# A change to a kernel

A Trainium2 kernel in raw Bass. Each change is traced through the code before it is run; then its result is given, and at the end why.

## The inputs

From the reference program:

~~~python
kernel_name = 'mk_prb_d1_jaxref_r8_8d8976'
~~~

The reference program's inputs, by name, type and shape:

~~~text
L0_attn_x: float32 [16, 256, 128]
L0_attn_Wq: float32 [1024, 128]
L0_attn_Wk: float32 [1024, 128]
L0_attn_Wv: float32 [1024, 128]
L0_attn_Wa: float32 [1024, 128]
L0_attn_ba: float32 [1024]
L0_attn_Wb: float32 [16, 128]
L0_attn_bb: float32 [16]
L0_attn_Wg: float32 [16, 128]
L0_attn_bg: float32 [16]
L0_attn_WaR: float32 [1024, 128]
L0_attn_baR: float32 [1024]
L0_attn_Wo: float32 [128, 1024]
L0_attn_ln_w: float32 [128]
L0_attn_ln_b: float32 [128]
L0_ffn_w1_w: float32 [512, 128]
L0_ffn_w1_s: float32 [512]
L0_ffn_w2_w: float32 [512, 128]
L0_ffn_w2_s: float32 [512]
L0_ffn_h1_w: float32 [512, 512]
L0_ffn_h1_s: float32 [512]
L0_ffn_h2_w: float32 [512, 512]
L0_ffn_h2_s: float32 [512]
L0_ffn_w3_w: float32 [128, 512]
L0_ffn_w3_s: float32 [128]
~~~

## The kernel

This version passes the check below. Parts that the changes do not touch are left out, as marked.

~~~python
import math
from contextlib import ExitStack
import numpy as np
import concourse.bass as bass
from concourse import mybir
F32 = mybir.dt.float32
I32 = mybir.dt.int32
ALU = mybir.AluOpType
ACT = mybir.ActivationFunctionType
AX = mybir.AxisListType
P = 128
B, T, DM = 16, 256, 128
H, DH = 16, 64
DI = H * DH
HID = 512
NBLK = B * T // P
QD = H // 4
NQ = B * QD
LAST = NQ - 1
C = 64
NCH = T // C
SUB = 32
MID = SUB // 2 - 1
BASE = 16
NM = 2 * NCH * 2
RING = 4
EPS = 1e-5
NORM_MIN2 = 1e-24
NORM_SHIFT = 20
EXP_MAX = 180.0
FFN_TOK = 512
GROUPS = B * T // FFN_TOK
LANE_STEPS = 2 * (BASE - 1) + 1
OPS = 6
LANE_W = BASE * SUB
LANE_RUN = LANE_W - BASE
WCOLS = 5 * 256
KF_S, QF_S, KP_S, KF_R, QF_R = range(5)
M_ID, M_BD, M_TRI, M_Z0, M_Z1 = 0, 128, 256, 448, 480
NCONST = 512
SEMAPHORES = {
# ... lines 42 to 60 left out
    "e_rel": "decays from the anchor", "e_k": "decays to the anchor", "e_full": "decays from the chunk's begin, and of the chunk",
    "kdiag": "K^ of the own half", "kfar": "K^ of the first half for the second",
    "kk": "k's operands", "kp": "k's operands of the predictions", "qq": "q's operands", "kf": "k against the state", "ea1": "one over S's gate", "kfull": "operands against the state",
    "kend": "k decayed to the chunk's end", "kT_ps": "turned in PSUM (2)", "kT_sb": "turned in SBUF (2)",
    "pr_ps": "products in PSUM (6 a quad)", "pr_sb": "masked in SBUF (6 a quad)", "n_sb": "N times beta or gamma (2 a quad)",
    "n_out": "N's diagonal blocks in DRAM (8 DMAs a quad)", "n_in": "one block a lane (2 DMAs)",
# ... lines 67 to 89 left out
def delta_rule_layer(nc, x, win, woT, wbg_in, bbg_in, nb_in, lnw, lnb,
                     w1T, w2T, h1T, h2T, w3T, s1, s2, sh1, sh2, s3, consts, out):
    ctx = ExitStack()
    with ctx:
        def sb(name, cols, dt=F32, rows=P):
            return ctx.enter_context(nc.sbuf_tensor(name, [rows, cols], dt))
        bank = [ctx.enter_context(nc.psum_tensor(f"bank{i}", [P, 512], F32)) for i in range(8)]
        s = {name: ctx.enter_context(nc.semaphore(name)) for name in SEMAPHORES}
# ... lines 98 to 107 left out
        def v3(ap, a):
            return ap.rearrange("p (a c) -> p a c", a=a)
        def v4(ap, a, b):
            return ap.rearrange("p (a b c) -> p a b c", a=a, b=b)
        block = ctx.enter_context(nc.Block())
        with ExitStack() as pa:
            def sa(name, cols):
                return pa.enter_context(nc.sbuf_tensor(name, [P, cols], F32))
# ... lines 116 to 132 left out
        with ExitStack() as pb:
            def sbb(name, cols, rows=P):
                return pb.enter_context(nc.sbuf_tensor(name, [rows, cols], F32))
            def ring(name, n, cols):
                return [sbb(f"{name}{i}", cols) for i in range(n)]
# ... lines 138 to 148 left out
            erel = sbb("erel", 4 * T)
            ek = sbb("ek", 4 * T + 2 * T + NM)
            efull = sbb("efull", 4 * (T - C))
            Kt = sbb("Kt", NM * 96)
            kend = sbb("kend", 4 * (T - C))
            kq = sbb("kq", 5 * 2 * T)
            KQF = ring("KQF", RING, 5 * 2 * (T - C))
# ... lines 156 to 158 left out
            AS = ring("AS", 3, NCH * 2 * 3 * C)
            AR = ring("AR", 3, NCH * 2 * 2 * C)
# ... lines 161 to 164 left out
            XF = sbb("XF", NM * C)
# ... lines 166 to 177 left out
        n_dram = nc.dram_tensor("n_dram", (2, 4, NM, SUB, SUB), F32).ap()
        x_dram = nc.dram_tensor("x_dram", (2, 4, NM, SUB, SUB), F32).ap()
        PA0, PA1, PR0, PR1, IV, SB, RB, OB = bank
        hd = [slice(h * DH, (h + 1) * DH) for h in range(2)]
        def kqf(n, kind, p, c):
            o = (kind * 2 + p) * (T - C) + (c - 1) * C
            return KQF[n % RING][:, o:o + C]
        def prod(n, y, c, p, kind):
            o = ((c * 2 + p) * (3 - y) + kind) * C
            return (AS, AR)[y][n % 3][:, o:o + C]
        def zf(n, y, c, p):
            m = y * 2 * NCH + c * 2 + p
            return Zf[n % 2][:, m * C:(m + 1) * C]
        def pc(t, p):
            return t[:, p * DH:(p + 1) * DH]
        def on(n):
            return 0 <= n <= LAST
        def need(eng, name, value):
            if value > 0:
                eng.wait_ge(s[name], value)
        @block.sync
        def _(sp):
# ... lines 200 to 217 left out
            def load_weights(n):
                need(sp, "v_ps", n)
                sp.dma_start(wt[:, :], win[(n // B) * P:(n // B + 1) * P, :]).then_inc(s["w_loaded"], 16)
            def load_wo(n):
                need(sp, "out_ps", n)
                sp.dma_start(v3(wo[:, :], 2), woT[(n // B) * 2 * P:(n // B + 1) * 2 * P, :].rearrange("(p r) m -> r p m", p=2)).then_inc(s["wo_loaded"], 16)
# ... lines 224 to 240 left out
            def blocks_out(n, y):
                need(sp, "n_sb", 2 * n + y + 1)
                if y == 0:
                    need(sp, "n_in", (n - 1) * 2 * 16)
                for e in range(4):
                    quad, cols = slice(e * SUB, (e + 1) * SUB), slice(e % 2 * SUB, (e % 2 + 1) * SUB)
                    src = (AS, AR)[y][n % 3][quad, :].rearrange("p (m k t) -> p m k t", m=2 * NCH, t=C)[:, :, 0, cols]
                    sp.dma_start(n_dram[n % 2, e, y * 2 * NCH:(y + 1) * 2 * NCH].rearrange("m s t -> s m t"), src).then_inc(s["n_out"], 16)
            def lanes_in(n):
                need(sp, "n_out", (n + 1) * 8 * 16)
                need(sp, "lane_step", n * LANE_STEPS)
                half_lanes = 4 * NM
                for j in range(2):
                    run = slice(j * (LANE_W + BASE), j * (LANE_W + BASE) + LANE_RUN)
                    sp.dma_start(lane_n[j * half_lanes:(j + 1) * half_lanes, 0:LANE_RUN],
                                 n_dram[n % 2].rearrange("e m s t -> (e m) (s t)")[:, run]).then_inc(s["n_in"], 16)
            def store(n):
                b = n % B
                need(sp, "acc_add", n + 1)
                sp.dma_start(out[b * T:(b + 1) * T, :].rearrange("(n p) m -> p n m", p=P), v3(acc[:, b * T:(b + 1) * T], 2)).then_inc(s["stored"], 16)
            def body(k):
                if on(k + 1):
                    lanes_out(k + 1)
                if on(k + 2):
                    blocks_out(k + 2, 0)
                    blocks_out(k + 2, 1)
                    lanes_in(k + 2)
                if on(k + 4) and (k + 4) % B == 0:
                    load_weights(k + 4)
                if on(k) and k % B == 0:
                    load_wo(k)
                if on(k - 1) and k - 1 >= (QD - 1) * B:
                    store(k - 1)
# ... lines 274 to 278 left out
        def _(pe):
# ... lines 280 to 329 left out
            def xh(n):
                return xhT[:, (n % B) * T:(n % B + 1) * T]
            def wcol(kind, p):
                return wt[:, kind * 256 + p * P:kind * 256 + (p + 1) * P]
            def project_kq(n):
                need(pe, "w_loaded", (n // B + 1) * 16)
                need(pe, "kT_sb", 2 * (n - 1))
                need(pe, "kn", n)
                need(pe, "vt_sb", n)
                for p in range(2):
                    ins = pe.matmul(PA0[:, p * T:(p + 1) * T], wcol(1, p), xh(n), start=True, stop=True)
                ins.then_inc(s["k_ps"], 1)
                for p in range(2):
                    ins = pe.matmul(PA1[:, p * T:(p + 1) * T], wcol(0, p), xh(n), start=True, stop=True)
                ins.then_inc(s["q_ps"], 1)
            def project_a(n):
                need(pe, "q_sb", n + 1)
                for p in range(2):
                    ins = pe.matmul(PA1[:, p * T:(p + 1) * T], wcol(2, p), xh(n), start=True, stop=True)
                ins.then_inc(s["a_ps"], 1)
            def norms(n):
                need(pe, "k_sq", n + 1)
                need(pe, "er_sb", n + 1)
                pe.matmul(PA1[:, :], cst[:, M_BD:M_BD + P], ksq[:, :], start=True, stop=True).then_inc(s["n2_ps"], 1)
            def project_r(n):
                need(pe, "ea_sb", n + 1)
                for p in range(2):
                    ins = pe.matmul(PA1[:, p * T:(p + 1) * T], wcol(3, p), xh(n), start=True, stop=True)
                ins.then_inc(s["r_ps"], 1)
            def project_v(n):
                need(pe, "n2_cl", n + 1)
                for c in range(NCH):
                    for h in range(2):
                        ins = pe.matmul(PA1[hd[h], c * P:(c + 1) * P], xh(n)[:, c * C:(c + 1) * C], wt[:, 4 * 256 + h * P:4 * 256 + (h + 1) * P],
                                        start=True, stop=True)
                ins.then_inc(s["v_ps"], 1)
            def turn_kend(n):
                need(pe, "kend", n + 1)
                need(pe, "kn", min(n + 2, NQ))
                need(pe, "vt_sb", min(n + 2, NQ))
                for y in range(2):
                    for m in range(6):
                        for h in range(2):
                            ins = pe.matmul((PA0, PA1)[y][hd[h], m * DH:(m + 1) * DH], kend[hd[h], (y * 6 + m) * C:(y * 6 + m + 1) * C],
                                            ident[hd[h], hd[h]], start=True, stop=True)
                    ins.then_inc(s["kT_ps"], 1)
            def products(n, g):
                y, chunks = (0, (g,)) if g < NCH else (1, (2 * (g - NCH), 2 * (g - NCH) + 1))
                kinds, kq_first = (3, 0) if y == 0 else (2, 3)
                dst = (PR0, PR1)[g % 2]
                need(pe, "kp", n + 1)
                need(pe, "qq", n + 1)
                need(pe, "kdiag", n + 1)
                need(pe, "kfar", n + 1)
                need(pe, "pr_sb", OPS * n + g - 1)
                for ci, c in enumerate(chunks):
                    for p in range(2):
                        m = (y * 2 + p) * NCH + c
                        o = (ci * 2 + p) * kinds * C
                        for i in range(2):
                            for h in range(2):
                                rhs = v3(kq[hd[h], :], 5)[:, kq_first:kq_first + kinds, p * T + c * C + i * SUB:p * T + c * C + (i + 1) * SUB]
                                ins = pe.matmul(v3(dst[hd[h], o:o + kinds * C], kinds)[:, :, i * SUB:(i + 1) * SUB],
                                                Kt[hd[h], m * 96 + i * SUB:m * 96 + i * SUB + C], rhs, start=True, stop=True)
                ins.then_inc(s["pr_ps"], 1)
            def level0_nx(n):
# ... lines 396 to 399 left out
                for y in range(2):
                    for c in range(NCH):
                        for p in range(2):
                            m = y * 2 * NCH + c * 2 + p
                            for h in range(2):
                                ins = pe.matmul(IV[hd[h], m * SUB:(m + 1) * SUB], prod(n, y, c, p, 0)[hd[h], :],
                                                v4(XF[hd[h], :], NM, 2)[:, m, :, 0:BASE], start=True, stop=True)
                ins.then_inc(s["nx0"], 1)
            def level0_zd(n):
                need(pe, "p0_sb", n + 1)
                need(pe, "zt", n + 1)
                for m in range(NM):
                    for h in range(2):
                        ins = pe.matmul(IV[hd[h], m * SUB:(m + 1) * SUB], P0[hd[h], m * C:(m + 1) * C],
                                        v4(Zf[n % 2][hd[h], :], NM, 2)[:, m, :, BASE:], start=True, stop=True)
                ins.then_inc(s["zd0"], 1)
            def level1_nx(n):
                need(pe, "xc", n + 1)
                for y in range(2):
                    for c in range(NCH):
                        for p in range(2):
                            m = y * 2 * NCH + c * 2 + p
                            for h in range(2):
                                r, t = slice(h * C, h * C + SUB), slice(h * C + SUB, (h + 1) * C)
                                ins = pe.matmul(IV[t, m * SUB:(m + 1) * SUB], prod(n, y, c, p, 0)[r, SUB:C], Xc[r, m * SUB:(m + 1) * SUB],
                                                start=True, stop=True)
                ins.then_inc(s["nx1"], 1)
            def level1_zd(n):
                need(pe, "p1_sb", n + 1)
                for m in range(NM):
                    for h in range(2):
                        r, t = slice(h * C, h * C + SUB), slice(h * C + SUB, (h + 1) * C)
                        ins = pe.matmul(IV[r, m * SUB:(m + 1) * SUB], P1[t, m * SUB:(m + 1) * SUB], Zf[n % 2][t, m * C + SUB:(m + 1) * C],
                                        start=True, stop=True)
                ins.then_inc(s["zd1"], 1)
            def s_w(n, c):
                need(pe, "ss_sb", 3 * n + c)
                need(pe, "r_sb", 4 * n + c)
                need(pe, "kfull", n + 1)
                for p in range(2):
                    for h in range(2):
                        ins = pe.matmul(pc(SB, p)[hd[h], :], kqf(n, KF_S, p, c)[hd[h], :], pc(Sst[c % 2], p)[hd[h], :], start=True, stop=True)
                ins.then_inc(s["sw_ps"], 1)
# ... lines 443 to 455 left out
            def s_s(n, c):
                need(pe, "sy_sb", 4 * n + c + 1)
                need(pe, "kT_sb", 2 * n + 2)
                for p in range(2):
                    for h in range(2):
                        o = (p * 3 + c) * C
                        ins = pe.matmul(SB[hd[h], 2 * P + p * DH:2 * P + (p + 1) * DH], kendT[n % 3][hd[h], o:o + C], pc(yS[c % 2], p)[hd[h], :],
                                        start=True, stop=True)
                ins.then_inc(s["ss_ps"], 1)
            def s_o(n, c):
                need(pe, "sy_sb", 4 * n + c + 1)
                if c == 0:
                    need(pe, "o_sb", n)
                for p in range(2):
                    for h in range(2):
                        o = OB[hd[h], c * P + p * C:c * P + (p + 1) * C]
                        pe.matmul(o, pc(yS[c % 2], p)[hd[h], :], prod(n, 0, c, p, 1)[hd[h], :], start=(c == 0 and p == 0), stop=False, skip_group_check=True)
                    if c:
                        for h in range(2):
                            o = OB[hd[h], c * P + p * C:c * P + (p + 1) * C]
                            pe.matmul(o, pc(Sst[c % 2], p)[hd[h], :], kqf(n, QF_S, p, c)[hd[h], :], start=False, stop=False, skip_group_check=True)
            def s_p(n, c):
                need(pe, "sy_sb", 4 * n + c + 1)
                need(pe, "ss_sb", 3 * n + min(c + 1, 3))
                for p in range(2):
                    for h in range(2):
                        o = SB[hd[h], 3 * P + p * DH:3 * P + (p + 1) * DH]
                        ins = pe.matmul(o, prod(n, 0, c, p, 2)[hd[h], :], pc(yS[c % 2], p)[hd[h], :], start=True, stop=(c == 0), skip_group_check=True)
                    if c:
                        for h in range(2):
                            o = SB[hd[h], 3 * P + p * DH:3 * P + (p + 1) * DH]
                            ins = pe.matmul(o, kqf(n, KP_S, p, c)[hd[h], :], pc(Sst[c % 2], p)[hd[h], :], start=False, stop=True, skip_group_check=True)
                ins.then_inc(s["sp_ps"], 1)
            def r_w(n, c):
                need(pe, "rs_sb", 3 * n + c)
                need(pe, "ry_sb", 4 * n + c)
                need(pe, "kfull", n + 1)
                for p in range(2):
                    for h in range(2):
                        ins = pe.matmul(pc(RB, p)[hd[h], :], kqf(n, KF_R, p, c)[hd[h], :], pc(Rst[c % 2], p)[hd[h], :], start=True, stop=True)
                ins.then_inc(s["rw_ps"], 1)
            def r_y(n, c):
                if c:
                    need(pe, "rw_sb", 3 * n + c)
                    w = wR[c % 2]
                else:
                    need(pe, "r_sb", 4 * n + 1)
                    need(pe, "ry_sb", 4 * n)
                    w = rS[0]
                for p in range(2):
                    for h in range(2):
                        ins = pe.matmul(RB[hd[h], P + p * DH:P + (p + 1) * DH], zf(n, 1, c, p)[hd[h], :], pc(w, p)[hd[h], :], start=True, stop=True)
                ins.then_inc(s["ry_ps"], 1)
            def r_s(n, c):
                need(pe, "ry_sb", 4 * n + c + 1)
                need(pe, "kT_sb", 2 * n + 2)
                for p in range(2):
                    for h in range(2):
                        o = (6 + p * 3 + c) * C
                        ins = pe.matmul(RB[hd[h], 2 * P + p * DH:2 * P + (p + 1) * DH], kendT[n % 3][hd[h], o:o + C], pc(yR[c % 2], p)[hd[h], :],
                                        start=True, stop=True)
                ins.then_inc(s["rs_ps"], 1)
            def r_o(n, c):
                need(pe, "ry_sb", 4 * n + c + 1)
                for p in range(2):
                    for h in range(2):
                        o = OB[hd[h], c * P + p * C:c * P + (p + 1) * C]
                        ins = pe.matmul(o, pc(yR[c % 2], p)[hd[h], :], prod(n, 1, c, p, 1)[hd[h], :], start=False, stop=(c == 0), skip_group_check=True)
                    if c:
                        for h in range(2):
                            o = OB[hd[h], c * P + p * C:c * P + (p + 1) * C]
                            ins = pe.matmul(o, pc(Rst[c % 2], p)[hd[h], :], kqf(n, QF_R, p, c)[hd[h], :], start=False, stop=True, skip_group_check=True)
                if c == 3:
                    ins.then_inc(s["o_ps"], 1)
            def project_out(n):
                need(pe, "o_sb", n + 1)
                need(pe, "wo_loaded", (n // B + 1) * 16)
                need(pe, "z1", min(n + 2, NQ))
                need(pe, "acc_add", n)
                for b in range(2):
                    for p in range(2):
                        ins = pe.matmul(IV[:, b * DM:(b + 1) * DM], oS[:, p * T + b * P:p * T + (b + 1) * P], wo[:, p * DM:(p + 1) * DM],
                                        start=(p == 0), stop=(p == 1))
                ins.then_inc(s["out_ps"], 1)
# ... lines 540 to 625 left out
        def _(dve):
            chain = [0]
            def link(ins):
                chain[0] += 1
                ins.then_inc(s["dve_link"], 1)
                dve.wait_ge(s["dve_link"], chain[0])
            def n3(t):
                return t[:, :].rearrange("p (n m) -> p n m", n=NBLK)
            def bc(col, n=DM):
                return col.unsqueeze(2).to_broadcast([P, NBLK, n])
            dve.memset(small[:, 0:1], 1.0)
            dve.memset(small[:, 1:2], 0.5 * NORM_SHIFT * math.log(2.0))
# ... lines 638 to 640 left out
            for i, (src, cen, dst) in enumerate(((xa, xc, xc), (xc, sq, sq))):
                link(dve.tensor_reduce(mean, n3(src), axis=AX.X, op=ALU.add))
                link(dve.tensor_scalar(mean, mean, 1.0 / DM, None, ALU.mult))
                dve.tensor_tensor(n3(cen), n3(src), bc(mean), ALU.subtract).then_inc(s["x_ready"], 1)
                dve.wait_ge(s["x_ready"], i + 1)
                dve.wait_ge(s["xc_sq"], i + 1)
                tmp = sq if i == 0 else acc
                link(dve.tensor_reduce(var, n3(tmp), axis=AX.X, op=ALU.add))
                dve.tensor_scalar(var, var, 1.0 / DM, None, ALU.mult).then_inc(s["stat_ready"], 1)
                dve.wait_ge(s["rstd_sq"], i + 1)
                link(dve.reciprocal(rstd, std))
                dve.tensor_tensor(n3(dst), n3(cen), bc(rstd), ALU.mult).then_inc(s["xn_ready"] if i == 0 else s["norm_done"], 1)
                dve.wait_ge(s["xn_ready"] if i == 0 else s["norm_done"], 1)
            dve.tensor_tensor(acc[:, :], xa[:, :], xc[:, :], ALU.add).then_inc(s["acc_init"], 1)
            dve.wait_ge(s["ld_small"], 16 * 6)
            dve.tensor_scalar(nba[:, :], nba[:, :], -1.0, None, ALU.mult).then_inc(s["nba"], 1)
            dve.wait_ge(s["bg_ps"], 2)
            for n in range(2):
                dve.tensor_tensor(v3(bsum[:, n * 512:(n + 1) * 512], 32), v3(bank[n][:, :], 32),
                                  bbg[:, :].unsqueeze(1).to_broadcast([P, 32, 4 * QD]), ALU.add).then_inc(s["bg_add"], 1)
            dve.wait_ge(s["acc_init"], 1)
            dve.wait_ge(s["ld_ffn"], 16 * 10)
            dve.drain().then_inc(s["ffn_added"], 1)
            with dve.Fori(0, GROUPS) as gi:
                for o in range(4):
                    dve.wait_ge(s["silu_sb"], gi * 4 + o + 1)
                    dve.scalar_tensor_tensor(out=hA[:, o * FFN_TOK:(o + 1) * FFN_TOK], in0=bank[2 * (o % 2) + 1][:, :], scalar=sc[:, 4 + o:5 + o],
                                             in1=silu[:, o * FFN_TOK:(o + 1) * FFN_TOK], op0=ALU.mult, op1=ALU.mult).then_inc(s["h1_sb"], 1)
                dve.wait_ge(s["down_ps"], gi + 1)
                dve.tensor_tensor(v3(dn[:, :], 4), v3(bank[4][:, :], 4), s3b[:, :].unsqueeze(1).to_broadcast([P, 4, DM]), ALU.mult).then_inc(s["down_used"], 1)
                dve.wait_ge(s["down_used"], gi + 1)
                av = acc[:, bass.ds(gi * FFN_TOK, FFN_TOK)]
# ... lines 673 to 684 left out
            def clamp_s(n):
                need(dve, "ea_sb", n + 1)
                dve.tensor_scalar(ea[:, 0:2 * T], ea[:, 0:2 * T], EXP_MAX, None, ALU.min).then_inc(s["cl_s"], 1)
            def clamp_r(n):
                need(dve, "er_sb", n + 1)
                dve.tensor_scalar(ea[:, 2 * T:], ea[:, 2 * T:], EXP_MAX, None, ALU.min).then_inc(s["cl_r"], 1)
            def clamp_norms(n):
                need(dve, "n2_ps", n + 1)
                need(dve, "kn", n)
                dve.tensor_scalar(n2[:, :], PA1[:, :], NORM_MIN2, None, ALU.max).then_inc(s["n2_cl"], 1)
            def norm_k(n):
                need(dve, "rn_sb", n + 1)
                need(dve, "kfull", n)
                need(dve, "kfar", n)
                dve.tensor_tensor(kn[:, :], PA0[:, :], n2[:, :], ALU.mult).then_inc(s["kn"], 1)
            def running_sums(n, y):
                need(dve, ("ls_sb", "lr_sb")[y], n + 1)
                if y == 0:
                    need(dve, "e_full", n)
                    need(dve, "dfar", n)
                o = slice(y * 2 * T, (y + 1) * 2 * T)
                dve.tensor_tensor_scan(cum[:, o], rst[:, :], dk[:, o], 0.0, ALU.mult, ALU.add).then_inc(s["cum"], 1)
            def from_anchors(n):
                need(dve, "cum", 2 * n + 2)
                cv = cum[:, :].rearrange("p (g t) -> p g t", t=SUB)
                dve.tensor_tensor(dk[:, 0:4 * T].rearrange("p (g t) -> p g t", t=SUB), cv,
                                  cv[:, :, MID:MID + 1].to_broadcast([P, 2 * NM, SUB]), ALU.subtract).then_inc(s["dm"], 1)
            def both(t):
                return t[:, :].unsqueeze(1).to_broadcast([P, 2, 2 * T])
            def scale_blocks(n, y):
                need(dve, "pr_sb", OPS * n + (NCH, OPS)[y])
                nv = (AS, AR)[y][n % 3][:, :].rearrange("p (c r k t) -> p c r k t", c=NCH, r=2, t=C)[:, :, :, 0, :]
                bv = betas[:, n * NM + y * 8:n * NM + y * 8 + 8].rearrange("p (r c) -> p c r", r=2).unsqueeze(3).to_broadcast([P, NCH, 2, C])
                dve.tensor_tensor(nv, nv, bv, ALU.mult).then_inc(s["n_sb"], 1)
            def own_half(n):
                need(dve, "e_k", n + 1)
                need(dve, "kn", n + 1)
                need(dve, "pr_ps", OPS * n)
                need(dve, "kend", n)
                for y in range(2):
                    ins = dve.tensor_tensor(v4(Kt[:, y * 8 * 96:(y + 1) * 8 * 96], 8, 3)[:, :, 0:3:2, :], v4(ek[:, y * 2 * T:(y + 1) * 2 * T], 8, 2), v4(kn[:, :], 8, 2), ALU.mult)
                ins.then_inc(s["kdiag"], 1)
            def operands_k(n):
                need(dve, "e_rel", n + 1)
                need(dve, "kn", n + 1)
                need(dve, "pr_ps", OPS * n)
                dve.tensor_tensor(v3(kq[:, :], 5)[:, 0:4:3, :], v3(erel[:, :], 2), both(kn), ALU.mult).then_inc(s["kk"], 1)
            def operands_q(n):
                need(dve, "e_rel", n + 1)
                need(dve, "q_sb", n + 1)
                need(dve, "pr_ps", OPS * n)
                dve.tensor_tensor(v3(kq[:, :], 5)[:, 1:5:3, :], v3(erel[:, :], 2), both(q), ALU.mult).then_inc(s["qq"], 1)
            def operands_prev(n):
                need(dve, "kk", n + 1)
                kv = v3(kq[:, :], 5)
                dve.scalar_tensor_tensor(out=kv[:, 2], in0=ea[:, 0:2 * T], scalar=1.0, in1=kv[:, 0], op0=ALU.add, op1=ALU.mult).then_inc(s["kp"], 1)
            def mask_products(n, g):
                need(dve, "pr_ps", OPS * n + g + 1)
                src = (PR0, PR1)[g % 2]
                if g < NCH:
                    dst, kinds, reps = AS[n % 3][:, g * 6 * C:(g + 1) * 6 * C], 3, 2
                else:
                    dst, kinds, reps = AR[n % 3][:, (g - NCH) * 8 * C:(g - NCH + 1) * 8 * C], 2, 4
                mask = cst[:, M_TRI:M_TRI + kinds * C].bitcast(I32).unsqueeze(1).to_broadcast([P, reps, kinds * C])
                dve.copy_predicated(v3(dst, reps), mask, v3(src[:, 0:reps * kinds * C], reps)).then_inc(s["pr_sb"], 1)
            def turn_inverse(n):
                need(dve, "x_in", (n + 1) * 4 * 16)
                need(dve, "ry_ps", 4 * (n - 1))
                dve.transpose(Zf[n % 2][:, :], XF[:, :]).then_inc(s["zt"], 1)
            def level0(n):
                need(dve, "zd0", n + 1)
                need(dve, "zt", n + 1)
                mask = v3(cst[:, M_Z0:M_Z0 + SUB].bitcast(I32), 2).unsqueeze(1).to_broadcast([P, NM, 2, BASE])
                src = v4(IV[:, :], NM, 2)
                zv = Zf[n % 2][:, :].rearrange("p (m i e t) -> p m i e t", m=NM, i=2, e=2)[:, :, :, 1, :]
                dve.copy_predicated(zv, mask, src).then_inc(s["z0"], 1)
            def turn_level0(n):
                need(dve, "z0", n + 1)
                need(dve, "nx1", n)
                dve.transpose(v3(Xc[:, :], NM), v3(Zf[n % 2][:, :], NM)[:, :, 0:SUB]).then_inc(s["xc"], 1)
            def level1(n):
                need(dve, "zd1", n + 1)
                mask = cst[:, M_Z1:M_Z1 + SUB].bitcast(I32).unsqueeze(1).to_broadcast([P, NM, SUB])
                dve.copy_predicated(v3(Zf[n % 2][:, :], NM)[:, :, SUB:], mask, v3(IV[:, :], NM)).then_inc(s["z1"], 1)
            def s_right(n, c):
                need(dve, "sw_ps", 3 * n + c)
                dve.tensor_tensor(wS[c % 2][:, :], vt[n % RING][:, c * P:(c + 1) * P], SB[:, 0:P], ALU.subtract).then_inc(s["sw_sb"], 1)
            def s_state(n, c):
                need(dve, "ss_ps", 3 * n + c + 1)
                if c == 0:
                    dve.tensor_copy(Sst[1][:, :], SB[:, 2 * P:3 * P]).then_inc(s["ss_sb"], 1)
                else:
                    need(dve, "ss_sb", 3 * n + c)
                    need(dve, "e_full", n + 1)
                    for p in range(2):
                        ins = dve.scalar_tensor_tensor(out=pc(Sst[(c + 1) % 2], p), in0=pc(Sst[c % 2], p), scalar=dec[n % RING][:, p * NCH + c:p * NCH + c + 1],
                                                       in1=SB[:, 2 * P + p * DH:2 * P + (p + 1) * DH], op0=ALU.mult, op1=ALU.add)
                    ins.then_inc(s["ss_sb"], 1)
            def s_clip(n, c):
                need(dve, "sp_ps", 4 * n + c + 1)
                left = SB[:, 3 * P:4 * P]
                dve.tensor_tensor(left, vt[n % RING][:, c * P:(c + 1) * P], left, ALU.subtract).then_inc(s["sr_sub"], 1)
                need(dve, "sr_sub", 4 * n + c + 1)
                dve.tensor_scalar(rS[c % 2][:, :], left, 1.0, -1.0, ALU.min, ALU.max).then_inc(s["r_sb"], 1)
            def r_right(n, c):
                need(dve, "rw_ps", 3 * n + c)
                need(dve, "r_sb", 4 * n + c + 1)
                dve.tensor_tensor(wR[c % 2][:, :], rS[c % 2][:, :], RB[:, 0:P], ALU.subtract).then_inc(s["rw_sb"], 1)
            def r_state(n, c):
                need(dve, "rs_ps", 3 * n + c + 1)
                if c == 0:
                    dve.tensor_copy(Rst[1][:, :], RB[:, 2 * P:3 * P]).then_inc(s["rs_sb"], 1)
                else:
                    need(dve, "rs_sb", 3 * n + c)
                    need(dve, "e_full", n + 1)
                    for p in range(2):
                        o = (2 + p) * NCH + c
                        ins = dve.scalar_tensor_tensor(out=pc(Rst[(c + 1) % 2], p), in0=pc(Rst[c % 2], p), scalar=dec[n % RING][:, o:o + 1],
                                                       in1=RB[:, 2 * P + p * DH:2 * P + (p + 1) * DH], op0=ALU.mult, op1=ALU.add)
                    ins.then_inc(s["rs_sb"], 1)
            def s_solved(n, c):
                need(dve, "sy_ps", 4 * n + c + 1)
                bv = betas[:, n * NM + 0 + c:n * NM + 0 + c + 5:4]
                dve.tensor_tensor(v3(yS[c % 2][:, :], 2), v3(SB[:, P:2 * P], 2), bv.unsqueeze(2).to_broadcast([P, 2, DH]), ALU.mult).then_inc(s["sy_sb"], 1)
            def r_solved(n, c):
                need(dve, "ry_ps", 4 * n + c + 1)
                bv = betas[:, n * NM + 8 + c:n * NM + 8 + c + 5:4]
                dve.tensor_tensor(v3(yR[c % 2][:, :], 2), v3(RB[:, P:2 * P], 2), bv.unsqueeze(2).to_broadcast([P, 2, DH]), ALU.mult).then_inc(s["ry_sb"], 1)
            def add_out(n):
                need(dve, "out_ps", n + 1)
                need(dve, "acc_add", n)
                t = acc[:, (n % B) * T:(n % B + 1) * T]
                dve.tensor_tensor(t, t, IV[:, 0:T], ALU.add).then_inc(s["acc_add"], 1)
            def body(k):
                a, b, l, d, e = on(k + 3), on(k + 2), on(k + 1), on(k), on(k - 1)
                if d:
                    s_solved(k, 0)
                if b:
                    mask_products(k + 2, 0)
                if d:
                    s_state(k, 0)
                if a:
                    clamp_s(k + 3)
                if b:
                    mask_products(k + 2, 1)
                if d:
                    s_clip(k, 0)
                if a:
                    clamp_r(k + 3)
                if b:
                    mask_products(k + 2, 2)
                if d:
                    s_right(k, 1)
                    r_solved(k, 0)
                if b:
                    mask_products(k + 2, 3)
                    scale_blocks(k + 2, 0)
                if d:
                    s_solved(k, 1)
                if a:
                    running_sums(k + 3, 0)
                    clamp_norms(k + 3)
                if d:
                    r_state(k, 0)
                if a:
                    running_sums(k + 3, 1)
                if b:
                    mask_products(k + 2, 4)
                if d:
                    s_state(k, 1)
                if b:
                    mask_products(k + 2, 5)
                    scale_blocks(k + 2, 1)
                if a:
                    from_anchors(k + 3)
                if d:
                    s_clip(k, 1)
                    r_right(k, 1)
                if a:
                    norm_k(k + 3)
                if e:
                    add_out(k - 1)
                if d:
                    s_right(k, 2)
                    r_solved(k, 1)
                if l:
                    turn_inverse(k + 1)
                if d:
                    s_solved(k, 2)
                    r_state(k, 1)
                    s_state(k, 2)
                if a:
                    own_half(k + 3)
                if d:
                    s_clip(k, 2)
                    r_right(k, 2)
                if a:
                    operands_k(k + 3)
                if l:
                    level0(k + 1)
                    turn_level0(k + 1)
                if d:
                    s_right(k, 3)
                    r_solved(k, 2)
                if a:
                    operands_q(k + 3)
                if d:
                    s_solved(k, 3)
                    r_state(k, 2)
                if a:
                    operands_prev(k + 3)
                if d:
                    s_clip(k, 3)
                    r_right(k, 3)
                if l:
                    level1(k + 1)
                if d:
                    r_solved(k, 3)
            for k in range(-3, LAST + 2):
                body(k)
        @block.gpsimd
        def _(pool):
            def far(n):
                need(pool, "cum", 2 * n + 2)
                need(pool, "e_k", n)
                cm = v3(cum[:, :], NM)
                anchor = cm[:, :, SUB + MID:SUB + MID + 1]
                pool.tensor_tensor(v3(dk[:, 4 * T:6 * T], NM), cm[:, :, 0:SUB], anchor.to_broadcast([P, NM, SUB]), ALU.subtract)
                pool.tensor_tensor(v3(dk[:, 6 * T:], NM), anchor, cm[:, :, C - 1:C], ALU.subtract).then_inc(s["dfar"], 1)
            def against_state(n):
                r = n % RING
                need(pool, "e_full", n + 1)
                need(pool, "kn", n + 1)
                need(pool, "q_sb", n + 1)
                need(pool, "o_ps", n - RING + 1)
                kv = v4(KQF[r][:, :], 5, 2)
                ef = v4(efull[:, :], 2, 2)
                def late(t):
                    return v3(t[:, :], 2)[:, :, C:].unsqueeze(1).to_broadcast([P, 2, 2, T - C])
                pool.tensor_tensor(kv[:, KF_S:KF_R + 1:3], ef, late(kn), ALU.mult).then_inc(s["kf"], 1)
                pool.tensor_tensor(kv[:, QF_S:QF_R + 1:3], ef, late(q), ALU.mult)
                need(pool, "kf", n + 1)
                need(pool, "ea1", n + 1)
                pool.tensor_tensor(kv[:, KP_S], v3(ea1[:, :], 2), kv[:, KF_S], ALU.mult).then_inc(s["kfull"], 1)
            def far_half(n):
                need(pool, "e_k", n + 1)
                need(pool, "kn", n + 1)
                need(pool, "pr_ps", OPS * n)
                need(pool, "kend", n)
                pool.tensor_tensor(v4(Kt[:, :], 2, 8)[:, :, :, SUB:2 * SUB], v4(ek[:, 4 * T:6 * T], 2, 8),
                                   v3(kn[:, :], 8)[:, :, 0:SUB].unsqueeze(1).to_broadcast([P, 2, 8, SUB]), ALU.mult).then_inc(s["kfar"], 1)
            def to_end(n):
                need(pool, "kdiag", n + 1)
                need(pool, "kfar", n + 1)
                need(pool, "kT_ps", 2 * n)
                pool.tensor_tensor(v4(kend[:, :], 4, 3), v4(Kt[:, :], 4, NCH)[:, :, 0:3, SUB:],
                                   v3(ek[:, 6 * T:], 4)[:, :, 0:3].unsqueeze(3).to_broadcast([P, 4, 3, C]), ALU.mult).then_inc(s["kend"], 1)
            def small_inverses(n):
                L = P
                done = n * LANE_STEPS
                need(pool, "x_out", n * 2 * 16)
                pool.tensor_copy(v3(lane_x[:, :], BASE)[:, :, 0:BASE], v3(lane_id[:, :], BASE)).then_inc(s["lane_step"], 1)
                need(pool, "n_in", (n + 1) * 2 * 16)
                xv = v3(lane_x[:, :], BASE)[:, :, 0:BASE]
                for m in range(BASE - 1):
                    rows = BASE - 1 - m
                    tv = lane_t[:, 0:rows * (m + 1)].rearrange("p (t j) -> p t j", t=rows)
                    need(pool, "lane_step", done + 2 * m + 1)
                    pool.tensor_tensor(tv, lane_n[:, m * SUB + m + 1:m * SUB + BASE].unsqueeze(2).to_broadcast([L, rows, m + 1]),
                                       xv[:, m, 0:m + 1].unsqueeze(1).to_broadcast([L, rows, m + 1]), ALU.mult).then_inc(s["lane_step"], 1)
                    need(pool, "lane_step", done + 2 * m + 2)
                    pool.tensor_tensor(xv[:, m + 1:, 0:m + 1], xv[:, m + 1:, 0:m + 1], tv, ALU.subtract).then_inc(s["lane_step"], 1)
            def body(k):
                if on(k + 1):
                    small_inverses(k + 1)
                if on(k + 3):
                    far(k + 3)
                    against_state(k + 3)
                    far_half(k + 3)
                    to_end(k + 3)
            pool.wait_ge(s["ffn_added"], GROUPS + 1)
            pool.wait_ge(s["bg_ready"], 1)
            for t in [lane_id, lane_x, XF]:
                pool.memset(t[:, :], 0.0)
            pool.drain().then_inc(s["zeroed"], 1)
            pool.wait_ge(s["zeroed"], 2)
            pool.memset(lane_id[:, 0:BASE * BASE:BASE + 1], 1.0)
            pool.drain().then_inc(s["ready"], 1)
            pool.wait_ge(s["ready"], 2)
            for k in range(-3, LAST + 2):
                body(k)
        @block.scalar
        def _(act):
            def stats(i, src, dst):
                act.wait_ge(s["x_ready"], i + 1)
                act.activation(dst[:, :], src[:, :], ACT.Square).then_inc(s["xc_sq"], 1)
                act.wait_ge(s["stat_ready"], i + 1)
                act.activation(st[:, 2 * NBLK:3 * NBLK], st[:, NBLK:2 * NBLK], ACT.Sqrt, bias=small[:, 2:3]).then_inc(s["rstd_sq"], 1)
            stats(0, xc, sq)
            stats(1, sq, acc)
            act.wait_ge(s["ld_small"], 16 * 6)
            for norm in range(2):
                for gr in range(8):
                    act.wait_ge(s["xnT_ps"], 8 * norm + gr + 1)
                    if norm == 0:
                        act.activation(xnT[:, gr * 512:(gr + 1) * 512], bank[gr][:, :], ACT.Copy).then_inc(s["xnT_sb"], 1)
                    else:
                        act.activation(xhT[:, gr * 512:(gr + 1) * 512], bank[gr][:, :], ACT.Identity, scale=lnp[:, 0:1], bias=lnp[:, 1:2]).then_inc(s["xnT_sb"], 1)
            for n in range(2):
                act.wait_ge(s["bg_add"], n + 1)
                src = bsum[:, n * 512:(n + 1) * 512].rearrange("p (b c g r) -> p g b c r", b=B // 2, c=NCH, g=QD)
                dst = betas[:, :].rearrange("p (g b r c) -> p g b c r", g=QD, b=B, r=4)
                for g in range(QD):
                    ins = act.activation(dst[:, g, n * (B // 2):(n + 1) * (B // 2)], src[:, g], ACT.Sigmoid)
            ins.then_inc(s["bg_ready"], 1)
            act.wait_ge(s["bg_ready"], 1)
            act.wait_ge(s["ld_ffn"], 16 * 10)
            with act.Fori(0, GROUPS) as gi:
                for o in range(4):
                    act.wait_ge(s["up_ps"], gi * 4 + o + 1)
                    act.activation(silu[:, o * FFN_TOK:(o + 1) * FFN_TOK], bank[2 * (o % 2)][:, :], ACT.Silu, scale=sc[:, o:o + 1]).then_inc(s["silu_sb"], 1)
                for o in range(4):
                    act.wait_ge(s["g1_ps"], gi * 4 + o + 1)
                    act.activation(hB[:, o * FFN_TOK:(o + 1) * FFN_TOK], bank[4 + o % 2][:, :], ACT.Gelu, scale=sc[:, 8 + o:9 + o]).then_inc(s["g1_sb"], 1)
                for o in range(4):
                    act.wait_ge(s["g2_ps"], gi * 4 + o + 1)
                    act.activation(hA[:, o * FFN_TOK:(o + 1) * FFN_TOK], bank[6 + o % 2][:, :], ACT.Gelu, scale=sc[:, 12 + o:13 + o]).then_inc(s["g2_sb"], 1)
            act.wait_ge(s["ready"], 2)
            act.wait_ge(s["nba"], 1)
            def squares(n):
                need(act, "k_ps", n + 1)
                for name in ("kfull", "kfar", "kdiag", "kk"):
                    need(act, name, n)
                act.activation(ksq[:, :], PA0[:, :], ACT.Square).then_inc(s["k_sq"], 1)
            def copy_q(n):
                need(act, "q_ps", n + 1)
                need(act, "qq", n)
                need(act, "kfull", n)
                act.activation(q[:, :], PA1[:, :], ACT.Copy).then_inc(s["q_sb"], 1)
            def gate(n, y):
                need(act, ("a_ps", "r_ps")[y], n + 1)
                if y == 0:
                    need(act, "kp", n)
                    need(act, "kfull", n)
                for p in range(2):
                    col = (n // B) * 4 + y * 2 + p
                    ins = act.activation(ea[:, (y * 2 + p) * T:(y * 2 + p + 1) * T], PA1[:, p * T:(p + 1) * T], ACT.Exp, scale=-1.0, bias=nba[:, col:col + 1])
                ins.then_inc(s[("ea_sb", "er_sb")[y]], 1)
            def gate_inverse(n):
                need(act, "cl_s", n + 1)
                need(act, "kfull", n)
                act.activation(v3(ea1[:, :], 2), v3(ea[:, 0:2 * T], 2)[:, :, C:], ACT.Identity, bias=small[:, 0:1]).then_inc(s["ea1"], 1)
            def log_decay(n, y):
                need(act, ("cl_s", "cl_r")[y], n + 1)
                need(act, "zd0", n - 2)
                o = slice(y * 2 * T, (y + 1) * 2 * T)
                act.activation(dk[:, o], ea[:, o], ACT.Ln, bias=small[:, 0:1]).then_inc(s[("ls_sb", "lr_sb")[y]], 1)
            def norms(n):
                need(act, "n2_cl", n + 1)
                act.activation(n2[:, :], n2[:, :], ACT.Ln, scale=float(2 ** NORM_SHIFT)).then_inc(s["rn_ln"], 1)
                need(act, "rn_ln", n + 1)
                act.activation(n2[:, :], n2[:, :], ACT.Exp, scale=-0.5, bias=small[:, 1:2]).then_inc(s["rn_sb"], 1)
            def copy_v(n):
                need(act, "v_ps", n + 1)
                need(act, "sr_sub", 4 * (n - RING + 1))
                act.activation(vt[n % RING][:, :], PA1[:, :], ACT.Copy).then_inc(s["vt_sb"], 1)
            def from_begin(n):
                need(act, "cum", 2 * n + 2)
                need(act, "kfull", n)
                need(act, "ss_sb", 3 * (n - RING + 1))
                need(act, "rs_sb", 3 * (n - RING + 1))
                act.activation(dec[n % RING][:, :], v3(cum[:, :], NM)[:, :, C - 1], ACT.Exp, scale=-1.0)
                act.activation(v3(efull[:, :], 4), v3(cum[:, :], 4)[:, :, C:], ACT.Exp, scale=-1.0).then_inc(s["e_full"], 1)
            def from_anchor(n):
                need(act, "dm", n + 1)
                need(act, "kp", n)
                need(act, "qq", n)
                act.activation(erel[:, :], dk[:, 0:4 * T], ACT.Exp, scale=-1.0).then_inc(s["e_rel"], 1)
            def to_anchor(n):
                need(act, "dm", n + 1)
                need(act, "dfar", n + 1)
                need(act, "kdiag", n)
                need(act, "kend", n)
                act.activation(ek[:, :], dk[:, :], ACT.Exp).then_inc(s["e_k"], 1)
            def copy_kend(n):
                need(act, "rs_ps", 3 * (n - 2))
                for y in range(2):
                    need(act, "kT_ps", 2 * n + y + 1)
                    act.activation(kendT[n % 3][:, y * 2 * (T - C):(y + 1) * 2 * (T - C)], (PA0, PA1)[y][:, 0:2 * (T - C)], ACT.Copy).then_inc(s["kT_sb"], 1)
            def level0(n):
                need(act, "nx0", n + 1)
                need(act, "e_k", min(n + 3, NQ))
                need(act, "e_rel", min(n + 3, NQ))
                act.activation(v4(P0[:, 0:NM * C], NM, 2)[:, :, :, 0:BASE], v4(IV[:, :], NM, 2), ACT.Copy, scale=-1.0).then_inc(s["p0_sb"], 1)
            def level1(n):
                need(act, "nx1", n + 1)
                act.activation(P1[:, :], IV[:, :], ACT.Copy, scale=-1.0).then_inc(s["p1_sb"], 1)
            def copy_out(n):
                need(act, "o_ps", n + 1)
                need(act, "out_ps", n)
                act.activation(oS[:, :].rearrange("p (r c t) -> p c r t", r=2, c=NCH), v4(OB[:, :], NCH, 2), ACT.Copy).then_inc(s["o_sb"], 1)
            def body(k):
                a, b, l, d, e = on(k + 3), on(k + 2), on(k + 1), on(k), on(k - 1)
                if a:
                    squares(k + 3)
                if e:
                    copy_out(k - 1)
                if a:
                    copy_q(k + 3)
                if a:
                    gate(k + 3, 0)
                    gate(k + 3, 1)
                if a:
                    gate_inverse(k + 3)
                    log_decay(k + 3, 0)
                    log_decay(k + 3, 1)
                if a:
                    norms(k + 3)
                    from_begin(k + 3)
                if a:
                    from_anchor(k + 3)
                if a:
                    to_anchor(k + 3)
                    copy_v(k + 3)
                if l:
                    level0(k + 1)
                if b:
                    copy_kend(k + 2)
                if l:
                    level1(k + 1)
            for k in range(-3, LAST + 2):
                body(k)
def kernel(**inputs):
    import concourse.bacc as _bacc
    from concourse import mybir as _mybir
    from concourse.bass_utils import run_bass_kernel_spmd as _run
    a = {k.removeprefix("L0_"): np.asarray(w) for k, w in inputs.items()}
    arrays = {
        "x": a["attn_x"].reshape(B * T, DM),
        "win": np.concatenate(
            [a[f"attn_{w}"].reshape(QD, 4 * DH, DM).transpose(0, 2, 1) for w in ("Wq", "Wk", "Wa", "WaR")]
            + [a["attn_Wv"].reshape(QD, 2, 2, DH, DM).transpose(0, 4, 2, 1, 3).reshape(QD, DM, 4 * DH)], axis=2).reshape(QD * DM, WCOLS),
        "woT": a["attn_Wo"].T,
        "wbg": np.stack([a["attn_Wb"], a["attn_Wg"]]).reshape(2, QD, 2, 2, DM).transpose(4, 3, 1, 0, 2).reshape(DM, 2 * H),
        "bbg": np.stack([a["attn_bb"], a["attn_bg"]]).reshape(2, QD, 2, 2).transpose(3, 1, 0, 2).reshape(2, 4 * QD),
        "nb": np.stack([a["attn_ba"].reshape(QD, 2, P), a["attn_baR"].reshape(QD, 2, P)], axis=1).transpose(3, 0, 1, 2).reshape(P, 4 * QD),
        "lnw": a["attn_ln_w"].reshape(DM, 1), "lnb": a["attn_ln_b"].reshape(DM, 1),
        "w1T": a["ffn_w1_w"].T, "w2T": a["ffn_w2_w"].T, "h1T": a["ffn_h1_w"].T, "h2T": a["ffn_h2_w"].T,
        "w3T": a["ffn_w3_w"].T,
        **{n: a[k].reshape(HID // P, P).T for n, k in (("s1", "ffn_w1_s"), ("s2", "ffn_w2_s"), ("sh1", "ffn_h1_s"), ("sh2", "ffn_h2_s"))},
        "s3": a["ffn_w3_s"],
        "consts": constant_tiles().reshape(P, NCONST),
    }
    nc = _bacc.Bacc("TRN2", target_bir_lowering=False, num_devices=1)
    feed, args = {}, []
    for name, w in arrays.items():
        w = np.ascontiguousarray(w)
        feed[f"in_{name}"] = w
        args.append(nc.dram_tensor(f"in_{name}", w.shape, _mybir.dt.from_np(w.dtype), kind="ExternalInput").ap())
    out = nc.dram_tensor("out_y", (B * T, DM), F32, kind="ExternalOutput").ap()
    delta_rule_layer(nc, *args, out)
    r = _run(nc, [feed], core_ids=[0])
    return r.results[0]["out_y"].reshape(B, T, DM)
~~~

## The check

Each version is built for the chip and then run in the instruction-level simulator with its race detector on. The run must end, and the outputs must be finite and agree with the reference within bounds. A version can fail by a data race, a semaphore race, a deadlock, NaN or inf, wrong values, a read of memory that it has not written, or a refusal by the build. The simulator fills memory that was never written with NaN and refuses most reads of bytes that still belong to an earlier tile.

## Change 1, to the kernel above

~~~diff
--- before.py
+++ after.py
@@ -933,12 +933,6 @@
                 need(pool, "kend", n)
                 pool.tensor_tensor(v4(Kt[:, :], 2, 8)[:, :, :, SUB:2 * SUB], v4(ek[:, 4 * T:6 * T], 2, 8),
                                    v3(kn[:, :], 8)[:, :, 0:SUB].unsqueeze(1).to_broadcast([P, 2, 8, SUB]), ALU.mult).then_inc(s["kfar"], 1)
-            def to_end(n):
-                need(pool, "kdiag", n + 1)
-                need(pool, "kfar", n + 1)
-                need(pool, "kT_ps", 2 * n)
-                pool.tensor_tensor(v4(kend[:, :], 4, 3), v4(Kt[:, :], 4, NCH)[:, :, 0:3, SUB:],
-                                   v3(ek[:, 6 * T:], 4)[:, :, 0:3].unsqueeze(3).to_broadcast([P, 4, 3, C]), ALU.mult).then_inc(s["kend"], 1)
             def small_inverses(n):
                 L = P
                 done = n * LANE_STEPS
@@ -961,7 +955,6 @@
                     far(k + 3)
                     against_state(k + 3)
                     far_half(k + 3)
-                    to_end(k + 3)
             pool.wait_ge(s["ffn_added"], GROUPS + 1)
             pool.wait_ge(s["bg_ready"], 1)
             for t in [lane_id, lane_x, XF]:
@@ -1066,6 +1059,16 @@
                 need(act, "kdiag", n)
                 need(act, "kend", n)
                 act.activation(ek[:, :], dk[:, :], ACT.Exp).then_inc(s["e_k"], 1)
+            def to_end(n):
+                need(act, "kdiag", n + 1)
+                need(act, "kfar", n + 1)
+                need(act, "kT_ps", 2 * n)
+                for m in range(4):
+                    for c in range(3):
+                        o = (m * NCH + c) * 96 + SUB
+                        ins = act.activation(kend[:, (m * 3 + c) * C:(m * 3 + c + 1) * C], Kt[:, o:o + C], ACT.Copy,
+                                             scale=ek[:, 6 * T + m * NCH + c:6 * T + m * NCH + c + 1])
+                ins.then_inc(s["kend"], 1)
             def copy_kend(n):
                 need(act, "rs_ps", 3 * (n - 2))
                 for y in range(2):
@@ -1112,6 +1115,8 @@
                     copy_kend(k + 2)
                 if l:
                     level1(k + 1)
+                if a:
+                    to_end(k + 3)
             for k in range(-3, LAST + 2):
                 body(k)
 def kernel(**inputs):
~~~

### Trace

1. The diff, hunk by hunk.
 - Hunk 1 removes pool's `to_end(n)`: waits on kdiag, kfar and kT_ps, reads of `Kt` and `ek[:, 6T:]`, a write of `kend`, and the increment of semaphore kend.
 - Hunk 2 removes its call after `far_half(k + 3)`.
 - Hunk 3 adds `to_end(n)` to the scalar block, with the same three waits, 12 activations (m 0..3, c 0..2) and one increment on the last.
 - Hunk 4 calls it for k+3 at the end of act's `body(k)`.

2. Indices. `Kt` has NM*96 = 1536 columns; the old view is [4, 4, 96] with chunks 0..2 and columns 32..95.
 - New start: (m*4+c)*96+32. m=0,c=0 gives 32:96; m=1,c=2 gives 608:672; m=3,c=2 gives 14*96+32 = 1376, so 1376:1440, within 1536.
 - Output: (m*3+c)*64. The last is 11*64 = 704:768, and `kend` has 4*192 = 768 columns. The 12 slices tile it exactly.
 - Scale: column 6T+m*4+c, the last being 1536+14 = 1550 of 1552. The old view of `ek[:, 6 * T:]` as [4, 4] picks the same element.
 The values are the same products in the same places.

3. Is the operand form legal on ScalarE? The Trainium skill's page "ScalarE: Activation LUTs" gives `func(scale * in + bias)` with scale an immediate or a [128,1] pointer, and lists copy as filler in every set. `Kt`, `ek` and `kend` are F32 in SBUF, and each scale slice is [P, 1]. Bias is left at its default, as in the other Copy calls. The tables page says Copy has its own operand handling in the back end, without naming a ban on a pointer scale. No printed rule refuses it; a small residue of doubt stays.

4. Could the scale be stale? `to_anchor(n)` writes `ek` on this same engine and increments e_k, and issue order alone would not make it visible. `to_end(n)` waits for `kdiag >= n+1`; `own_half(n)` on DVE first waits for `e_k >= n+1`. So kdiag carries the completion of the exponential back to act. kfar carries it too, through `need(pool, "e_k", n + 1)`. Closed for the scale columns.

5. `Kt` reads. Own-half columns 0:32 and 64:96 come from `own_half` (`0:3:2`), counted by kdiag; the middle 32:64 comes from `far_half`, counted by kfar. Both are waited to n+1. The next overwrites wait `need(dve, "kend", n)` and `need(pool, "kend", n)`. For quad 1 that is kend >= 1, after all 12 activations of quad 0. The increment sits on the twelfth, and the DVE, PSUM and TensorE pages call ACT a strict FIFO; the twelve write disjoint columns. Does the twelfth's completion cover the eleven before it? On one in-order ScalarE datapath with equal-sized instructions, it does. `gate` has the same shape, with one increment after two activations.

6. `kend` write against PE reads. `turn_kend(n-1)` reads all of `kend` and increments kT_ps twice, the second after y=1. `need(act, "kT_ps", 2 * n)` requires all turns up to quad n-1. For n=0 no wait; for n=1, 2; for n=63, 126. PE reads after `need(pe, "kend", n + 1)`. Closed both ways.

7. `ek` overwrite. `to_anchor(n+1)` waits `kend >= n+1`, now an increment from its own queue in the previous body. It is issued before and can complete, so there is no self-wait.

8. Does anything on act between `to_anchor(k+3)` and the new, later `to_end(k+3)` clobber its inputs? In between come `copy_v` (vt), `level0` (P0), `copy_kend` (kendT) and `level1` (P1). Where P0 and P1 are declared is left out. `level0` waits only for e_k and e_rel, which are completions of readers of `dk`. If P0 or P1 shared bytes with `ek` or `Kt`, then in the old version they would race with DVE's and pool's reads, since neither function waits for kdiag, kfar or kend. So the passing code excludes that overlap.

9. Deadlock, first trips. k=-3: act runs squares(0) through copy_v(0), then to_end(0), waiting for kdiag 1 and kfar 1. DVE `own_half(0)` needs e_k 1 and kn 1; pool `far_half(0)` follows `against_state(0)`, which needs e_full, kn, q_sb and ea1. All come from act calls already issued, or from DVE in the same body. Then kend=1.
 k=-2: `own_half(1)` and `far_half(1)` need kend 1, which is there. `copy_kend(0)` needs kT_ps 1 and 2; `turn_kend(0)` needs kend 1, kn 2 and vt_sb 2. copy_v(1) precedes copy_kend(0) on act, and norm_k(1) does not wait for to_end(1). Then to_end(1) needs kT_ps 2, already waited for by copy_kend(0).

10. Middle trip, k=10. to_end(13) stands behind level1(11), which needs nx1 from PE, which needs xc from DVE's `turn_level0(11)` in body 10. DVE reaches that after `own_half(13)`, which needs kend 13, from to_end(12) at the end of act's body 9. That one waits for kdiag 13 and kfar 13, from body 9 of DVE and pool. Pool's body 10 first runs `small_inverses(11)`, fed by sync's `lanes_in(11)` in sync's body 9, then `far_half(13)`. Does `level1` close a loop? level1(11) depends on kend 13 through DVE, not on kend 14. Each dependency on kend points to the previous body.

11. PE order (PE's `body` is left out). `project_kq(14)` needs kT_sb 26, i.e. copy_kend(12), which precedes to_end(13) on act. `turn_kend(13)` needs kn 15 and vt_sb 15, so it belongs to the following trip, and copy_kend(13) is also in act's body 11. The later kend 14 therefore meets no earlier consumer among the printed waits.
 Last trip: a ends at k=60 with to_end(63); copy_kend(63) runs at k=61. Counts end at kend=64.

12. Waits gone from pool. Pool no longer waits for kdiag or kT_ps. Its remaining accesses: `far` waits cum and e_k; `against_state` waits o_ps for the KQF slot; `far_half` waits pr_ps and kend; lanes wait x_out and n_in. None leaned on the removed waits. With to_end gone, `far(k+4)` may start earlier, but `need(pool, "e_k", n)` protects `dk[4T:]`, while dfar and cum protect the rest. Semaphore kend still has one incrementing engine.

13. Weighing. No fault is found. The riskiest access is the pointer scale from `ek`, written on the same engine; `need(act, "kdiag", n + 1)` closes it through DVE's wait on e_k. Remaining doubt lies in PE's unprinted body and Copy's operand handling. The forecast is a pass.

Verdict before the run: it passes the check (chance of passing: 90 in 100).

### Result

The version passed the check.

## Why change 1 passed

A near version deadlocked:

~~~text
DeadlockException: Deadlock detected!
simulate(): machine quiescent with 7 timeline(s) still parked — deadlock:
  Core 0: ACT waits for an instruction of its own.
  The program has branches, so an instruction said to be still to come may never run.
  Core 0: ACT is stuck at I-49051 (Activation, kernel.py:1061): kend (Sem166) is 0 and must be >= 1. ACT I-49067 (Activation, kernel.py:1069) would add 1, but comes 14 instructions after this wait, on the same engine; 63 more instructions would add to it.
[cut]
~~~

From that version to this one:

~~~diff
--- before.py
+++ after.py
@@ -1110,6 +1110,4 @@
                     to_anchor(k + 3)
                     copy_v(k + 3)
-                if b:
-                    to_end(k + 2)
                 if l:
                     level0(k + 1)
@@ -1118,4 +1116,6 @@
                 if l:
                     level1(k + 1)
+                if a:
+                    to_end(k + 3)
             for k in range(-3, LAST + 2):
                 body(k)
~~~

The riskiest point is act waiting on its own queue. `to_anchor(n)` holds `need(act, "kend", n)`, and after the change only act increments kend, so `to_end(n - 1)` must be issued before `to_anchor(n)`. The code decides this by the order of calls in act's `body(k)`. With `to_end(k + 3)` last in the body, `to_end(0)` is issued at k = -3, and `to_anchor(1)` at k = -2 meets kend = 1.

In the near version `to_end(k + 2)` stood after `to_anchor(k + 3)`. At k = -3 `on(-1)` is false, so it is skipped. At k = -2 `to_anchor(1)` waits for kend >= 1, while `to_end(0)` comes later on the same queue. The message says so: kend is 0 and must be >= 1, and the instruction that would add 1 comes 14 later on the same engine.

The end position also closes no loop through kdiag or kfar. `own_half(k + 3)` and `far_half(k + 3)` need kend = k + 3, given at the end of the previous body. The same-engine read of `ek` as scale is ordered through DVE: `need(act, "kdiag", n + 1)` follows `need(dve, "e_k", n + 1)`. In the old kernel pool gave kend, so act could not block itself.

The trace in hindsight. The forecast was right. Step 7 decided it, and steps 9 and 10 carried the order through the other engines.
Step 5, "the DVE, PSUM and TensorE pages call ACT a strict FIFO": the PSUM and TensorE pages do; the VectorE pages do not say it of ACT.
Step 8, "`level0` waits only for e_k and e_rel": it also has `need(act, "nx0", n + 1)`. Its claim of a race with DVE's reads is too wide for P1: `level1` waits for nx1, which needs xc, and DVE issues `turn_level0(k + 1)` after `own_half(k + 3)`; pool's reads are what the argument needs.
Step 8 also rests on the left-out declarations of P0 and P1, and it infers from the old version's pass that no overlap exists. Step 11 rests on PE's left-out body.
The pass settles, for this build and simulator, that Copy with a [P, 1] scale is accepted, and that no race or deadlock arises from the unseen lines; it settles nothing on the chip (not run).

To carry over. When the increment of a semaphore moves onto an engine that also waits for it, check by hand for the first trips that each increment is issued before the wait that needs it on that in-order queue.
